# A change to a kernel

A Trainium2 kernel in raw Bass for eight cores. Each change is traced through the code before it is run; then its result is given, and at the end why.

## The inputs

From the reference program:

~~~python
kernel_name = 'mk_sandwich_d1_jaxref_1024_ff3187'
def setup_inputs(seed: int = 0):
    np.random.seed(seed)
    _w = jnp.asarray
    def _L0_attn_setup():
        import jax, jax.numpy as jnp
        import numpy as np
        B, S, H, HS, BLK = (4, 4096, 16, 1024, 64)
        D = HS // H
        key = jax.random.key(seed)
        ks = jax.random.split(key, 7)
        s = np.float32(1.0 / np.sqrt(HS))
        return {'hidden_states': jax.random.normal(ks[0], (B, S, HS), jnp.float32), 'Wq': jax.random.normal(ks[1], (HS, HS), jnp.float32) * s, 'bq': jax.random.normal(ks[2], (HS,), jnp.float32) * s, 'Wk': jax.random.normal(ks[3], (HS, HS), jnp.float32) * s, 'bk': jax.random.normal(ks[4], (HS,), jnp.float32) * s, 'Wv': jax.random.normal(ks[5], (HS, HS), jnp.float32) * s, 'bv': jax.random.normal(ks[6], (HS,), jnp.float32) * s}
    _L0_attn_in = _L0_attn_setup()
    def _L0_ffn_setup():
        import jax, jax.numpy as jnp
        import numpy as np
        DIM = 1024
        HIDDEN = 3072
        SCALE = 1.0 / 127.0
        def _dequant(w_int, dtype):
            return w_int.astype(dtype) * jnp.asarray(SCALE, dtype)
        key = jax.random.key(seed)
        k_x, k_g, k_u, k_d = jax.random.split(key, 4)
        x = jax.random.normal(k_x, (4, 2048, DIM), dtype=jnp.float32)
        w_gate = jax.random.randint(k_g, (HIDDEN, DIM), -127, 128, dtype=jnp.int32)
        w_up = jax.random.randint(k_u, (HIDDEN, DIM), -127, 128, dtype=jnp.int32)
        w_down = jax.random.randint(k_d, (DIM, HIDDEN), -127, 128, dtype=jnp.int32)
        return {'x': x, 'w_gate': w_gate, 'w_up': w_up, 'w_down': w_down}
    _L0_ffn_in = _L0_ffn_setup()
    _d = {
        "L0_attn_hidden_states": _L0_attn_in["hidden_states"],
        "L0_attn_Wq": _L0_attn_in["Wq"],
        "L0_attn_bq": _L0_attn_in["bq"],
        "L0_attn_Wk": _L0_attn_in["Wk"],
        "L0_attn_bk": _L0_attn_in["bk"],
        "L0_attn_Wv": _L0_attn_in["Wv"],
        "L0_attn_bv": _L0_attn_in["bv"],
        "L0_ffn_w_gate": _L0_ffn_in["w_gate"],
        "L0_ffn_w_up": _L0_ffn_in["w_up"],
        "L0_ffn_w_down": _L0_ffn_in["w_down"],
    }
    _x0 = _d["L0_attn_hidden_states"]
    _d["L0_attn_hidden_states"] = jax.random.normal(jax.random.fold_in(jax.random.key(seed), 1), (8, 4096, 1024), dtype=_x0.dtype)
    del _x0
    return _d
~~~

## The kernel

This version passes the check below. Parts that the changes do not touch are left out, as marked.

~~~python
import numpy as np
import concourse.bass as bass
import concourse.mybir as mybir
from concourse.bass_utils import run_bass_kernel_spmd
F32 = mybir.dt.float32
BF16 = mybir.dt.bfloat16
I32 = mybir.dt.int32
AF = mybir.ActivationFunctionType
ALU = mybir.AluOpType
S = 4096
DM = 1024
H = 16
FF = 3072
NT = S // 128
NCH = S // 512
NU = 8
NHC = FF // 128
NSLOT = NCH * NU
QSCALE = 0.125
DQ = float(np.float32(1.0 / 127.0))
S2 = DQ * DQ
EPS = 1e-5
VW = H * 65
PW = 4 * 1024
KW = 3 * 512 + 64
WHERE = {(0, 0): (2, 384), (0, 1): (2, 0), (1, 1): (2, 128), (1, 2): (3, 0),
         (2, 2): (3, 128), (2, 3): (3, 256), (3, 3): (3, 384), (3, 4): (2, 256)}
WQKV, MID, KV, PQ, TOP = 0, 49152, 98304, 147456, 172032
SLOTS = [(c, u) for c in range(NCH) for u in range(NU)]
KSEQ = [("h", 0, 0), ("h", 0, 1), ("h", 1, 0), ("h", 1, 1), ("h", 0, 2), ("h", 1, 2),
# ... lines 31 to 34 left out
K_OUT = {(a // 2 if kind == "h" else a, u): i + 1 for i, (kind, a, u) in enumerate(KSEQ)}
V_ORDER = [(0, 0), (1, 0), (2, 0), (0, 1), (1, 1), (2, 1), (3, 0), (3, 1)]
VSEQ = [(0, j, n) for n in range(2) for j in range(4)]
# ... lines 38 to 41 left out
V_OUT = {(4 * c + j, n): i + 1 for i, (c, j, n) in enumerate(VSEQ)}
UNITS = (1, 3, 0, 2)
TILES = [4 * c + j for c in (1, 2, 3, 4, 5, 6, 7, 0) for j in range(4)]
def masked_by(n):
    return 4 * (n + 1) + max(0, n + 1 - (NSLOT - NU))
def stored_by(buffer, count):
    return 16 * ((count - 1 - buffer) // 3 + 1)
class Queue:
    def __init__(self, e):
        self.e, self.seen = e, {}
    def wait_ge(self, sem, value):
        if self.seen.get(id(sem), 0) < value:
            self.e.wait_ge(sem, value)
            self.seen[id(sem)] = value
def build_nc():
    nc = bass.Bass("TRN2", target_bir_lowering=False)
    def dram_in(name, shape, dtype):
        return nc.dram_tensor(name, shape, dtype, kind="ExternalInput").ap()
# ... lines 60 to 69 left out
    out_d = nc.dram_tensor("out", [S, DM], F32, kind="ExternalOutput").ap()
    attn_d = nc.dram_tensor("attn_d", [S, DM], F32, kind="Internal").ap()
    x1_d = nc.dram_tensor("x1_d", [S, DM], F32, kind="Internal").ap()
    wgb_d = nc.dram_tensor("wgb_d", [NHC, 128, 1024], BF16, kind="Internal").ap()
    wub_d = nc.dram_tensor("wub_d", [NHC, 128, 1024], BF16, kind="Internal").ap()
    wdb_d = nc.dram_tensor("wdb_d", [NHC, 128, 1024], BF16, kind="Internal").ap()
    base = (nc.sbuf_base + 31) // 32 * 32
    def at(name, off, cols, dtype):
        return nc.alloc_sbuf_tensor_at(name, [128, cols], dtype, offset=base + off)
# ... lines 79 to 93 left out
    wst = at("wst", TOP, 4 * 1024, F32)
    gacc = at("gacc", TOP + 8192, VW, F32)
    ast = at("ast", TOP + 32768, 3 * 512, F32)
    wg_sb = at("wg_sb", WQKV, NHC * 1024, BF16)
    wu_sb = at("wu_sb", MID, NHC * 1024, BF16)
    wd_sb = at("wd_sb", KV, NHC * 1024, BF16)
    hsw = at("hsw", PQ, NHC * 512, BF16)
    x2T = at("x2T", TOP, 2 * 4096, BF16)
    xx = at("xx", TOP + 16384, 2 * DM, F32)
    attn = at("attn", TOP + 24576, DM, F32)
    xn2 = at("xn2", TOP + 28672, DM, BF16)
    sgb = at("sgb", TOP + 30720, 2 * 512, BF16)
    x1r = at("x1r", TOP + 34816, DM, F32)
    ident = at("ident_sb", TOP + 38912, 128, BF16)
    small = at("small", TOP + 39168, 184, F32)
    bqs, bk = small[:, 0:8], small[:, 8:16]
    mhalf = small[:, 16:17]
    st4 = small[:, 160:184]
    rzs = [small[:, 17 + i * 8:25 + i * 8] for i in range(3)]
    def st_(k):
        return small[:, 49 + k * 12:61 + k * 12]
    def mv_(k):
        return small[:, 109 + k * 2:111 + k * 2]
    def sc_(k, i):
        return small[:, 119 + k * 4 + i:120 + k * 4 + i]
    ps = nc.alloc_psum_tensor("ps", [128, 8 * 512], F32)
    rot, pc, psS = ps[:, 0:1024], ps[:, 1024:2048], ps[:, 2048:4096]
    gp, upp, yp = ps[:, 0:1024], ps[:, 1024:2048], ps[:, 2048:4096]
    def x_at(t):
        if t in (3, 4, 5):
            return (xx[:, 0:DM], xx[:, DM:2 * DM], attn[:])[t - 3]
        return xst[:, (t % 3) * DM:(t % 3 + 1) * DM]
    def xn_at(t):
        return xn[:, (t % 2) * DM:(t % 2 + 1) * DM]
    def xT_tile(t):
        return xTs[t // 4 % 3].rearrange("p (d k) -> p d k", d=8)[
            :, :, t % 4 * 128:(t % 4 + 1) * 128]
    def xT_bank(t):
        return psS[:, (t % 4) * 512:(t % 4 + 1) * 512].bitcast(BF16)
    def xT_sl(c, dc, lo, w):
        return xTs[c % 3][:, dc * 512 + lo:dc * 512 + lo + w]
    def rot_at(b):
        return rot[:, b * 512:(b + 1) * 512]
    def v_slot(t):
        return 10 if t == 0 else (t - 1) % 10
    def q_buf(c, u):
        o = (c * NU + u) % 2 * 512
        return qb[:, o:o + 512]
# ... lines 142 to 147 left out
    def v_tile(t, u, h):
        o = v_slot(t) * VW + (2 * u + h) * 65
        return v_sb[:, o:o + 65]
    def p_unit(c, u, i):
        o = (c * NU + u) % 2 * PW + i * 1024
        return pb[:, o:o + 1024].rearrange("p (h e) -> p h e", h=2)
    def s_bank(i):
        buf = 1 if i in (3, 2) else 0
        return psS[:, buf * 1024:(buf + 1) * 1024]
# ... lines 157 to 168 left out
    def span_of(c, i):
        return (128, 384) if i == 2 and c == 0 else (0, 512)
    w_stage = [wst[:, i * 1024:(i + 1) * 1024] for i in range(4)] + [xx[:, 0:DM], xx[:, DM:]]
    def wq_place(u):
        return u - 2 if u >= 6 else u % 4
    def xx_at(i):
        return xx[:, (i % 2) * DM:(i % 2 + 1) * DM]
    def x2T_at(n):
        return x2T[:, (n % 2) * 4096:(n % 2 + 1) * 4096]
    def ys_at(i):
        return yp[:, (i % 2) * 1024:(i % 2 + 1) * 1024]
    def half2(g):
        return slice((g % 2) * 512, (g % 2 + 1) * 512)
    def as_at(i, w):
        return ast[:, i % 3 * 512:i % 3 * 512 + w]
    def last_parts():
        ys = ys_at(NT - 1)
        return [(ys[:, 0:512], 0), (ys[:, 512:768], 512), (gp[:, 0:256], 768)]
    def sem(name):
        return nc.alloc_semaphore(name)
# ... lines 189 to 200 left out
    s_gate, s_silu, s_up, s_h = sem("s_gate"), sem("s_silu"), sem("s_up"), sem("s_h")
    s_y, s_var4, s_rstd4, s_ybias = sem("s_y"), sem("s_var4"), sem("s_rstd4"), sem("s_ybias")
    s_yn, s_yf, s_ylast = sem("s_yn"), sem("s_yf"), sem("s_ylast")
# ... lines 204 to 210 left out
    d_at, d_xx = sem("d_at"), [sem("d_xx%d" % i) for i in range(2)]
    d_x1 = [sem("d_x1%d" % i) for i in range(2)]
    d_x2T = [sem("d_x2T%d" % i) for i in range(4)]
    d_wg = [sem("d_wg%d" % i) for i in range(NHC // 2)]
    d_wd = [sem("d_wd%d" % i) for i in range(NHC // 2)]
    d_xr, d_out, d_end = sem("d_xr"), sem("d_out"), sem("d_end")
    def x_count(t):
        return 16 if t < 6 else 16 * (t // 3)
    def x_sem(t):
        return d_x[t if t < 6 else t % 3]
    def x1_count(i):
        return 16 * (i // 2 + 1)
    def wait_xT(q, t):
        if t < 8:
            q.wait_ge(s_xT, t + 1)
        else:
            q.wait_ge(d_xt[t % 4], 16 * (t // 4 - 1))
    def wk_staged(q, u):
        q.wait_ge(d_ws[u % 4], 16 * (u // 4 + 1))
    def wv_staged(q, i):
        q.wait_ge(d_ws[i % 4], 16 * (i // 4 + 3))
    def wq_staged(q, u):
        if u >= 6:
            q.wait_ge(d_ws[u - 2], 16)
        else:
            q.wait_ge(d_ws[u % 4], 16 * (u // 4 + 5))
    def tensor_program():
        te, q = nc.tensor, Queue(nc.tensor)
# ... lines 239 to 247 left out
        def transposes(t):
            q.wait_ge(s_xn, t + 1)
            q.wait_ge(s_ident, 1)
            if t >= 4:
                q.wait_ge(s_xT, t - 3)
            bank = xT_bank(t)
            for d in range(8):
                mm = te.transpose(bank[:, d * 128:(d + 1) * 128],
                                  xn_at(t)[:, d * 128:(d + 1) * 128], ident[:])
            mm.then_inc(s_tp, 1)
# ... lines 258 to 262 left out
        def k_half(p, u):
            c, h = p // 2, p % 2
            groups[1] += 1
            bank = rot_bank(s_k, groups[1])
            wk_wait(u)
            wait_xT(q, 2 * p)
            wait_xT(q, 2 * p + 1)
            for dc in range(8):
                mm = te.matmul(bank[:, 0:256], wk_sb[:, u * 1024 + dc * 128:u * 1024 + (dc + 1) * 128],
                               xT_sl(c, dc, h * 256, 256), start=(dc == 0), stop=(dc == 7))
            mm.then_inc(s_kmm, 1)
# ... lines 274 to 333 left out
        def pv(n):
            c, u = SLOTS[n]
            if n:
                q.wait_ge(s_ctx, n)
            q.wait_ge(s_p, 4 * n + 4)
            q.wait_ge(s_mask, masked_by(n))
            q.wait_ge(s_v, max(V_OUT[t, u // 4] for t in range(4 * c, 4 * c + 5)))
            j0 = 1 if c == 0 else 0
            for h in (0, 1):
# ... lines 343 to 350 left out
                for j in range(4):
                    mm = te.matmul(pc[:, h * 512 + 260:h * 512 + 325],
                                   p_unit(c, u, 0)[:, h, j * 128:(j + 1) * 128],
                                   v_tile(4 * c + 1 + j, u, h), start=(j == 0), stop=(j == 3))
            mm.then_inc(s_pv, 1)
        def gate(g):
            n, hc = g // NHC, g % NHC
            if g < 2:
                q.wait_ge(*free[g])
            else:
                q.wait_ge(s_silu, g - 1)
            for j in range(4):
                q.wait_ge(d_x2T[j], 16 * (n + 1))
            q.wait_ge(d_wg[hc // 2], 32)
            for dc in range(8):
                mm = te.matmul(gp[:, half2(g)], wg_sb[:, hc * 1024 + dc * 128:hc * 1024 + (dc + 1) * 128],
                               x2T_at(n)[:, dc * 512:(dc + 1) * 512], start=(dc == 0), stop=(dc == 7))
            mm.then_inc(s_gate, 1)
        def up(g):
            n, hc = g // NHC, g % NHC
            if g >= 2:
                q.wait_ge(s_h, g - 1)
            else:
                q.wait_ge(s_ctx, NSLOT)
            for dc in range(8):
                mm = te.matmul(upp[:, half2(g)], wu_sb[:, hc * 1024 + dc * 128:hc * 1024 + (dc + 1) * 128],
                               x2T_at(n)[:, dc * 512:(dc + 1) * 512], start=(dc == 0), stop=(dc == 7))
            mm.then_inc(s_up, 1)
        def down(i):
            n, tt = i // 4, i % 4
            if i >= 2:
                q.wait_ge(s_yf, i - 1)
            else:
                q.wait_ge(s_p, 4 * NSLOT)
            for hc in range(NHC):
                if tt == 0:
                    q.wait_ge(s_h, NHC * n + hc + 1)
                    q.wait_ge(d_wd[hc // 2], 16)
                for half in (0, 1):
                    mm = te.matmul(ys_at(i)[:, half * 512:(half + 1) * 512],
                                   hsw[:, hc * 512 + tt * 128:hc * 512 + (tt + 1) * 128],
                                   wd_sb[:, hc * DM + half * 512:hc * DM + (half + 1) * 512],
                                   start=(hc == 0), stop=(hc == NHC - 1))
            mm.then_inc(s_y, 1)
        def down_last():
            q.wait_ge(s_yf, NT - 2)
            for out, lo in last_parts():
                w = out.shape[1]
                for hc in range(NHC):
                    mm = te.matmul(out, hsw[:, hc * 512 + 384:(hc + 1) * 512],
                                   wd_sb[:, hc * DM + lo:hc * DM + lo + w],
                                   start=(hc == 0), stop=(hc == NHC - 1))
                mm.then_inc(s_ylast, 1)
        transposes(0)
        transposes(1)
        k_half(0, 0)
# ... lines 407 to 463 left out
        for n in range(NCH):
# ... lines 465 to 467 left out
                    gate(g)
                if g >= 2:
                    up(g)
            for i in range(4 * n, 4 * n + 4):
                if i == NT - 1:
                    down_last()
                else:
                    down(i)
    def vector_program():
        dv, q = nc.vector, Queue(nc.vector)
        bns = [0]
        lns = [0]
        def mean_var(k, lo, hi):
            bns[0] += 1
            dv.bn_stats(st_(k)[:, 0:6], lo)
            dv.bn_stats(st_(k)[:, 6:12], hi).then_inc(s_bn, 1)
            q.wait_ge(s_bn, bns[0])
            dv.bn_aggr(mv_(k), st_(k)).then_inc(s_mv, 1)
            q.wait_ge(s_mv, bns[0])
        def normalise(k, out, src):
            return dv.tensor_scalar(out, src, mv_(k)[:, 0:1], sc_(k, 1), ALU.subtract, ALU.mult)
# ... lines 489 to 567 left out
        def tile0_out():
            q.wait_ge(s_ctx, NSLOT)
            for i in range(2):
                to_attn(NSLOT + i, 1, 8, gacc[:, i * 520:(i + 1) * 520].rearrange(
                    "p (h t e) -> p h t e", t=1, e=65))
        def ln_b(i):
            q.wait_ge(d_at, 16 * (i + 1))
            mean_var(0, attn[:, 0:512], attn[:, 512:1024])
            dv.tensor_scalar(sc_(0, 0), mv_(0)[:, 1:2], EPS, None, ALU.add).then_inc(s_var2, 1)
# ... lines 577 to 583 left out
        def ln_d(i):
            q.wait_ge(s_x1, i + 1)
            mean_var(1, xx_at(i)[:, 0:512], xx_at(i)[:, 512:1024])
            dv.tensor_scalar(sc_(1, 0), mv_(1)[:, 1:2], EPS, None, ALU.add).then_inc(s_var3, 1)
        def ln_e(i):
            q.wait_ge(s_rstd3, i + 1)
# ... lines 590 to 593 left out
        def h_out(g):
            hc = g % NHC
            q.wait_ge(s_silu, g + 1)
            q.wait_ge(s_up, g + 1)
            dv.tensor_tensor(hsw[:, hc * 512:(hc + 1) * 512], upp[:, half2(g)],
                             sgb[:, half2(g)], ALU.mult).then_inc(s_h, 1)
        def y_out(i):
            ys = ys_at(i)
            q.wait_ge(s_y, i + 1)
            mean_var(2, ys[:, 0:512], ys[:, 512:1024])
            dv.tensor_scalar(sc_(2, 0), mv_(2)[:, 1:2], EPS / (S2 * S2), None,
                             ALU.add).then_inc(s_var4, 1)
            q.wait_ge(s_rstd4, i + 1)
            dv.scalar_tensor_tensor(sc_(2, 3), mv_(2)[:, 0:1], -1.0, sc_(2, 1),
                                    ALU.mult, ALU.mult).then_inc(s_ybias, 1)
            q.wait_ge(s_yn, i + 1)
            q.wait_ge(d_xr, 16 * (i + 1))
            dv.tensor_add(x1r[:], x1r[:], ys).then_inc(s_yf, 1)
        def y_last():
            i, xr, mv = NT - 1, xx[:, 0:DM], mv_(2)
            parts = last_parts()
            for p, (out, lo) in enumerate(parts):
                q.wait_ge(s_ylast, p + 1)
                for col in range(0, out.shape[1], 256):
                    k = (lo + col) // 256
                    dv.bn_stats(st4[:, k * 6:k * 6 + 6], out[:, col:col + 256]).then_inc(s_bn, 1)
            bns[0] += 4
            q.wait_ge(s_bn, bns[0])
            dv.bn_aggr(mv, st4).then_inc(s_mv, 1)
            q.wait_ge(s_mv, bns[0] - 3)
            dv.tensor_scalar(sc_(2, 0), mv[:, 1:2], EPS / (S2 * S2), None, ALU.add).then_inc(s_var4, 1)
            for out, _ in parts[0:2]:
                lns[0] += 1
                dv.tensor_scalar(out, out, mv[:, 0:1], None, ALU.subtract).then_inc(s_ln, 1)
            q.wait_ge(s_rstd4, i + 1)
            dv.scalar_tensor_tensor(sc_(2, 3), mv[:, 0:1], -1.0, sc_(2, 1),
                                    ALU.mult, ALU.mult).then_inc(s_ybias, 1)
            q.wait_ge(s_ln, lns[0])
            q.wait_ge(d_xx[0], 16 * (NT // 2 + 1))
            for out, lo in parts:
                cols = slice(lo, lo + out.shape[1])
                if lo < 768:
                    dv.scalar_tensor_tensor(xr[:, cols], out, sc_(2, 1), xr[:, cols],
                                            ALU.mult, ALU.add).then_inc(s_yf, 1)
                else:
                    q.wait_ge(s_yn, i + 1)
                    dv.tensor_add(xr[:, cols], xr[:, cols], out).then_inc(s_yf, 1)
        q_bank, v_bank, turn = {}, {}, [len(K_PRO)]
        for key in VSEQ[:8]:
# ... lines 643 to 705 left out
        for n in range(NCH):
            for hc in range(NHC):
                g = NHC * n + hc
                h_out(g)
                if g == 3:
                    tile0_out()
                i, step = 4 * (n + 1) + hc // 6, hc % 6
                if n + 1 < NCH and 1 <= step < 5:
                    ln_steps[step - 1](i)
            for i in range(4 * n, 4 * n + 4):
                if i == NT - 1:
                    y_last()
                else:
                    y_out(i)
    def scalar_program():
        ac, q = nc.scalar, Queue(nc.scalar)
        done = [0]
        def wk_cast(u):
            wk_staged(q, u)
            ac.activation(wk_sb[:, u * 1024:(u + 1) * 1024], w_stage[u % 4],
                          AF.Identity).then_inc(s_wka, 1)
        def wq_cast(u):
            wq_staged(q, u)
            ac.activation(wq_sb[:, u * 1024:(u + 1) * 1024], w_stage[wq_place(u)],
                          AF.Identity).then_inc(s_wq, 1)
        def xT_out(t):
            q.wait_ge(s_tp, t + 1)
            ac.activation(xT_tile(t), xT_bank(t).rearrange("p (d k) -> p d k", d=8),
                          AF.Identity).then_inc(s_xT, 1)
        def keys(out, bank, u):
            return ac.activation(out, bank, AF.Identity, bias=bk[:, u:u + 1], scale=1.0)
# ... lines 737 to 755 left out
        def exp(n, i):
            c, u = SLOTS[n]
            q.wait_ge(s_score, 4 * n + UNITS.index(i) + 1)
            lo, hi = span_of(c, i)
            ac.activation(p_unit(c, u, i)[:, :, lo:hi],
                          s_bank(i).rearrange("p (h e) -> p h e", h=2)[:, :, lo:hi],
                          AF.Exp).then_inc(s_p, 1)
        def silu(g):
            q.wait_ge(s_gate, g + 1)
            if g >= 2:
                q.wait_ge(s_h, g - 1)
            ac.activation(sgb[:, half2(g)], gp[:, half2(g)], AF.Silu, scale=DQ).then_inc(s_silu, 1)
        def y_norm(i):
            q.wait_ge(s_ybias, i + 1)
            out = last_parts()[2][0] if i == NT - 1 else ys_at(i)
            ac.activation(out, out, AF.Identity, bias=sc_(2, 3), scale=sc_(2, 1)).then_inc(s_yn, 1)
        k_bank, turn = {}, len(K_PRO)
        for i, (kind, a, u) in enumerate(K_PRO):
            if kind == "g":
                k_bank[a, u] = i % 2
        turn += 9
        for n, (c, u) in enumerate(SLOTS):
# ... lines 778 to 780 left out
            turn += (n + 1 < NSLOT) + (c + 1 < NCH) + (c == NCH - 2 and u >= 6)
        ac.dma_start(bqs, bq_d).then_inc(d_bias, 16)
        ac.dma_start(bk, bk_d).then_inc(d_bias, 16)
        q.wait_ge(s_mhalf, 1)
        ac.activation(sc_(0, 3), mhalf, AF.Exp)
# ... lines 786 to 825 left out
                wq_cast(n + 4)
        for n in range(NCH):
            for hc in range(NHC):
                silu(NHC * n + hc)
            for i in range(4 * n, 4 * n + 4):
                y_norm(i)
    def gpsimd_program():
        po, q = nc.gpsimd, Queue(nc.gpsimd)
        zeros = [0]
        own = [(s_ones, 1)]
        def power(k, var, rstd, i):
            q.wait_ge(var, i + 1)
            q.wait_ge(s_mhalf, 1)
            q.wait_ge(s_mask, zeros[0])
            own[0] = (rstd, i + 1)
            po.tensor_tensor(sc_(k, 1), sc_(k, 0), mhalf, ALU.pow).then_inc(rstd, 1)
        def mask(n, i):
            c, u = SLOTS[n]
            pg = p_unit(c, u, i)
            up, down = slice(64, 128), slice(0, 64)
            q.wait_ge(s_p, 4 * n + UNITS.index(i) + 1)
            q.wait_ge(*own[0])
            def both(rows, col):
                q.wait_ge(s_mask, zeros[0])
                zeros[0] += 1
                po.memset(pg[rows].rearrange("p h (g e) -> p h g e", g=2)[:, :, :, col:col + 64],
                          0.0).then_inc(s_mask, 1)
            def one(rows, col, w):
                q.wait_ge(s_mask, zeros[0])
                zeros[0] += 1
                po.memset(pg[rows, :, col:col + w], 0.0).then_inc(s_mask, 1)
            if i == 2 and c == 0:
                one(down, 128, 128)
# ... lines 859 to 866 left out
        def x1_store(i):
            t = TILES[i]
            q.wait_ge(s_x1, i + 1)
            po.dma_start(x1_d[t * 128:(t + 1) * 128, :], xx_at(i)).then_inc(d_x1[i % 2], 16)
        def ffn_load(i, w_sb, w_d, d):
            po.dma_start(w_sb[:, i * 2048:(i + 1) * 2048].rearrange("p (u e) -> p u e", u=2),
                         w_d[2 * i:2 * i + 2].rearrange("u p e -> p u e")).then_inc(d, 16)
        def gate_up_load(i):
            ffn_load(i, wg_sb, wgb_d, d_wg[i])
            ffn_load(i, wu_sb, wub_d, d_wg[i])
        def ln1_power(t):
            power(3 + t % 2, s_var1, s_rstd1, t)
        casts = [(w[i], wb[i]) for w, wb in ((wgT_d, wgb_d), (wuT_d, wub_d), (wdT_d, wdb_d))
                 for i in range(NHC)]
        po.memset(ident[:], 1.0).then_inc(s_id0, 1)
        q.wait_ge(s_id0, 1)
        po.affine_select(ident[:], ident[:], [[-1, 128]], ALU.is_equal, 0.0,
                         base=0, channel_multiplier=1).then_inc(s_ident, 1)
        po.memset(v_sb[:, 64:11 * VW:65], 1.0).then_inc(s_ones, 1)
        for t in range(8):
            ln1_power(t)
        for n, (c, u) in enumerate(SLOTS):
# ... lines 889 to 898 left out
            for w, wb in casts[max(n - 8, 0) * 3 // 2:max(n - 7, 0) * 3 // 2]:
                po.dma_start(wb, w).then_inc(d_cast, 16)
            if c == NCH - 1:
                q.wait_ge(d_cast, 16 * len(casts))
                q.wait_ge(s_k, len(KSEQ))
                q.wait_ge(s_vmm, len(VSEQ))
                q.wait_ge(s_qmm, 7 * NU)
                wait_xT(q, NT - 1)
                gate_up_load(u)
        q.wait_ge(s_score, 4 * NSLOT)
        q.wait_ge(s_up, 2)
        for n in range(NCH):
            for hc in range(NHC):
# ... lines 912 to 915 left out
                    x1_store(i)
                if n + 1 < NCH and step == 3:
                    power(1, s_var3, s_rstd3, i)
                if n == 0 and 2 <= hc < 6:
                    gate_up_load(hc + 6)
                elif n == 0 and 6 <= hc < 18:
                    ffn_load(hc - 6, wd_sb, wdb_d, d_wd[hc - 6])
            for i in range(4 * n, 4 * n + 4):
                power(2, s_var4, s_rstd4, i)
                if i < NT - 1:
                    t = TILES[i]
                    q.wait_ge(s_yf, i + 1)
                    po.dma_start(out_d[t * 128:(t + 1) * 128, :], x1r[:]).then_inc(d_out, 16)
    def sync_program():
        sy, q = nc.sync, Queue(nc.sync)
        def x_load(t):
            if t >= 9:
                q.wait_ge(s_xn, t - 2)
            elif t >= 6:
                q.wait_ge(s_xn, t - 5)
            sy.dma_start(x_at(t), x_in[t * 128:(t + 1) * 128, :]).then_inc(x_sem(t), 16)
        def wk_load(u):
            if u >= 4:
                q.wait_ge(s_wka, u - 3)
            sy.dma_start(w_stage[u % 4], wk_d[u]).then_inc(d_ws[u % 4], 16)
# ... lines 941 to 1003 left out
        def y_last():
            i, t = NT - 1, TILES[NT - 1]
            q.wait_ge(d_x1[1], x1_count(i))
            q.wait_ge(d_x1[0], x1_count(i - 1))
            q.wait_ge(s_xn2, NT)
            sy.dma_start(xx[:, 0:DM], x1_d[t * 128:(t + 1) * 128, :]).then_inc(d_xx[0], 16)
            for lo, hi, parts in ((0, 512, 1), (512, 1024, 3)):
                q.wait_ge(s_yf, NT - 1 + parts)
                sy.dma_start(out_d[t * 128:(t + 1) * 128, lo:hi], xx[:, lo:hi]).then_inc(d_end, 16)
# ... lines 1013 to 1062 left out
    K_PRO = KSEQ[:-6 * NU]
# ... lines 1064 to 1071 left out
    def rows(w, n):
        w = np.asarray(w).reshape(n, 128, -1, 128)
        return np.ascontiguousarray(w.transpose(0, 3, 2, 1)).reshape(n, 128, -1)
# ... lines 1075 to 1090 left out
~~~

## The check

Each version is built for the chip and then run in the instruction-level simulator with its race detector on. The run must end, and the outputs must be finite and agree with the reference within bounds. A version can fail by a data race, a semaphore race, a deadlock, NaN or inf, wrong values, a read of memory that it has not written, or a refusal by the build. The simulator fills memory that was never written with NaN and refuses most reads of bytes that still belong to an earlier tile.

## Change 1, to the kernel above

~~~diff
--- before.py
+++ after.py
@@ -42,6 +42,16 @@
 V_OUT = {(4 * c + j, n): i + 1 for i, (c, j, n) in enumerate(VSEQ)}
 UNITS = (1, 3, 0, 2)
 TILES = [4 * c + j for c in (1, 2, 3, 4, 5, 6, 7, 0) for j in range(4)]
+RING = 6
+STREAM = [("gate" if kind == 0 else "up", hc) for hc in range(NHC) for kind in (0, 1)
+          if kind == 0 or hc % 4 == 3]
+UP_KEPT = [hc for hc in range(NHC) if hc % 4 != 3]
+HK = NHC // 2
+PAIRS = NT // 2 - 1
+M3, M4, M1, M5, M2, M7, M6 = range(1, 8)
+HS1, HS5, HS2, HS7, HS6 = range(1, 6)
+W11, W12, W21, W22, WS1, WS6, WS7 = range(7)
+W_SLICES = 4
 def masked_by(n):
     return 4 * (n + 1) + max(0, n + 1 - (NSLOT - NU))
 def stored_by(buffer, count):
@@ -94,28 +104,34 @@
     wst = at("wst", TOP, 4 * 1024, F32)
     gacc = at("gacc", TOP + 8192, VW, F32)
     ast = at("ast", TOP + 32768, 3 * 512, F32)
-    wg_sb = at("wg_sb", WQKV, NHC * 1024, BF16)
-    wu_sb = at("wu_sb", MID, NHC * 1024, BF16)
-    wd_sb = at("wd_sb", KV, NHC * 1024, BF16)
+    ring = at("ring", WQKV, RING * 1024, BF16)
+    wu_sb = at("wu_sb", WQKV + RING * 2048, len(UP_KEPT) * 1024, BF16)
+    wd_sb = at("wd_sb", MID, 7 * HK * 512, BF16)
+    hx = at("hx", KV + 36864, 3 * HK * 128, BF16)
+    cT = at("cT", KV + 46080, 512, F32)
     hsw = at("hsw", PQ, NHC * 512, BF16)
     x2T = at("x2T", TOP, 2 * 4096, BF16)
     xx = at("xx", TOP + 16384, 2 * DM, F32)
     attn = at("attn", TOP + 24576, DM, F32)
     xn2 = at("xn2", TOP + 28672, DM, BF16)
     sgb = at("sgb", TOP + 30720, 2 * 512, BF16)
+    cs = at("cs", TOP + 32768, 512, F32)
     x1r = at("x1r", TOP + 34816, DM, F32)
     ident = at("ident_sb", TOP + 38912, 128, BF16)
-    small = at("small", TOP + 39168, 184, F32)
+    small = at("small", TOP + 39168, 202, F32)
     bqs, bk = small[:, 0:8], small[:, 8:16]
     mhalf = small[:, 16:17]
     st4 = small[:, 160:184]
     rzs = [small[:, 17 + i * 8:25 + i * 8] for i in range(3)]
     def st_(k):
-        return small[:, 49 + k * 12:61 + k * 12]
+        return small[:, 184:196] if k == 5 else small[:, 49 + k * 12:61 + k * 12]
     def mv_(k):
-        return small[:, 109 + k * 2:111 + k * 2]
+        return small[:, 196:198] if k == 5 else small[:, 109 + k * 2:111 + k * 2]
     def sc_(k, i):
-        return small[:, 119 + k * 4 + i:120 + k * 4 + i]
+        o = 198 + i if k == 5 else 119 + k * 4 + i
+        return small[:, o:o + 1]
+    def yk(i):
+        return 5 if i % 2 else 2
     ps = nc.alloc_psum_tensor("ps", [128, 8 * 512], F32)
     rot, pc, psS = ps[:, 0:1024], ps[:, 1024:2048], ps[:, 2048:4096]
     gp, upp, yp = ps[:, 0:1024], ps[:, 1024:2048], ps[:, 2048:4096]
@@ -176,7 +192,31 @@
     def x2T_at(n):
         return x2T[:, (n % 2) * 4096:(n % 2 + 1) * 4096]
     def ys_at(i):
-        return yp[:, (i % 2) * 1024:(i % 2 + 1) * 1024]
+        return ps[:, i % 4 * 1024:(i % 4 + 1) * 1024]
+    def c_bank(P, row, col):
+        o = P % 2 * 2048 + row * 1024 + col * 512
+        return ps[:, o:o + 512]
+    def h_at(hc, tile):
+        return hsw[:, hc * 512 + tile * 128:hc * 512 + (tile + 1) * 128]
+    def h_rows(lo, hi, tile):
+        return hsw[:, lo * 512:hi * 512].rearrange("p (k t) -> p k t", k=hi - lo)[
+            :, :, tile * 128:(tile + 1) * 128]
+    def hx_at(s, k):
+        return hx[:, (s * HK + k) * 128:(s * HK + k + 1) * 128]
+    def hx_rows(s, lo, hi):
+        return hx[:, (s * HK + lo) * 128:(s * HK + hi) * 128].rearrange(
+            "p (k t) -> p k t", k=hi - lo)
+    def w_at(b, k, lo=0, hi=512):
+        return wd_sb[:, (b * HK + k) * 512 + lo:(b * HK + k) * 512 + hi]
+    def w_rows(b, lo, hi):
+        return wd_sb[:, (b * HK + lo) * 512:(b * HK + hi) * 512]
+    def ring_at(k):
+        return ring[:, k % RING * 1024:(k % RING + 1) * 1024]
+    def stream_index(kind, g):
+        return g // NHC * len(STREAM) + STREAM.index((kind, g % NHC))
+    def hs_count(P, s, part=1):
+        n, p = P // 2, P % 2
+        return 15 * n + s + (10 if p else 5 * part)
     def half2(g):
         return slice((g % 2) * 512, (g % 2 + 1) * 512)
     def as_at(i, w):
@@ -211,8 +251,13 @@
     d_at, d_xx = sem("d_at"), [sem("d_xx%d" % i) for i in range(2)]
     d_x1 = [sem("d_x1%d" % i) for i in range(2)]
     d_x2T = [sem("d_x2T%d" % i) for i in range(4)]
-    d_wg = [sem("d_wg%d" % i) for i in range(NHC // 2)]
-    d_wd = [sem("d_wd%d" % i) for i in range(NHC // 2)]
+    d_fill = [sem("d_fill%d" % i) for i in range(RING)]
+    d_ring = [sem("d_ring%d" % i) for i in range(RING)]
+    d_wu = [sem("d_wu%d" % i) for i in range(len(UP_KEPT) // 2)]
+    d_wd = [sem("d_wd%d" % i) for i in range(4)]
+    s_ws, s_hs, s_m = sem("s_ws"), sem("s_hs"), sem("s_m")
+    s_s3, s_s34, s_t, s_u = sem("s_s3"), sem("s_s34"), sem("s_t"), sem("s_u")
+    s_w, s_c11, s_c22 = sem("s_w"), sem("s_c11"), sem("s_c22")
     d_xr, d_out, d_end = sem("d_xr"), sem("d_out"), sem("d_end")
     def x_count(t):
         return 16 if t < 6 else 16 * (t // 3)
@@ -353,17 +398,26 @@
                                    p_unit(c, u, 0)[:, h, j * 128:(j + 1) * 128],
                                    v_tile(4 * c + 1 + j, u, h), start=(j == 0), stop=(j == 3))
             mm.then_inc(s_pv, 1)
+        def streamed(kind, g):
+            k = stream_index(kind, g)
+            if k < RING:
+                q.wait_ge(d_fill[k], 16)
+            else:
+                q.wait_ge(d_ring[k % RING], 16 * (k // RING))
+            return ring_at(k)
         def gate(g):
             n, hc = g // NHC, g % NHC
             if g < 2:
                 q.wait_ge(*free[g])
             else:
                 q.wait_ge(s_silu, g - 1)
+            if n and hc < 2:
+                q.wait_ge(s_yf, 4 * n - 2)
             for j in range(4):
                 q.wait_ge(d_x2T[j], 16 * (n + 1))
-            q.wait_ge(d_wg[hc // 2], 32)
+            w = streamed("gate", g)
             for dc in range(8):
-                mm = te.matmul(gp[:, half2(g)], wg_sb[:, hc * 1024 + dc * 128:hc * 1024 + (dc + 1) * 128],
+                mm = te.matmul(gp[:, half2(g)], w[:, dc * 128:(dc + 1) * 128],
                                x2T_at(n)[:, dc * 512:(dc + 1) * 512], start=(dc == 0), stop=(dc == 7))
             mm.then_inc(s_gate, 1)
         def up(g):
@@ -372,35 +426,91 @@
                 q.wait_ge(s_h, g - 1)
             else:
                 q.wait_ge(s_ctx, NSLOT)
+            if hc % 4 == 3:
+                w = streamed("up", g)
+            else:
+                r = UP_KEPT.index(hc)
+                q.wait_ge(d_wu[r // 2], 16)
+                w = wu_sb[:, r * 1024:(r + 1) * 1024]
             for dc in range(8):
-                mm = te.matmul(upp[:, half2(g)], wu_sb[:, hc * 1024 + dc * 128:hc * 1024 + (dc + 1) * 128],
+                mm = te.matmul(upp[:, half2(g)], w[:, dc * 128:(dc + 1) * 128],
                                x2T_at(n)[:, dc * 512:(dc + 1) * 512], start=(dc == 0), stop=(dc == 7))
             mm.then_inc(s_up, 1)
-        def down(i):
-            n, tt = i // 4, i % 4
-            if i >= 2:
-                q.wait_ge(s_yf, i - 1)
-            else:
+        def down_pair(P):
+            n, p = P // 2, P % 2
+            ta, tb = 2 * p, 2 * p + 1
+            c11, c12 = c_bank(P, 0, 0), c_bank(P, 0, 1)
+            c21, c22 = c_bank(P, 1, 0), c_bank(P, 1, 1)
+            if p == 0:
+                q.wait_ge(s_silu, NHC * (n + 1))
+            elif n == 0:
                 q.wait_ge(s_p, 4 * NSLOT)
-            for hc in range(NHC):
-                if tt == 0:
-                    q.wait_ge(s_h, NHC * n + hc + 1)
-                    q.wait_ge(d_wd[hc // 2], 16)
-                for half in (0, 1):
-                    mm = te.matmul(ys_at(i)[:, half * 512:(half + 1) * 512],
-                                   hsw[:, hc * 512 + tt * 128:hc * 512 + (tt + 1) * 128],
-                                   wd_sb[:, hc * DM + half * 512:hc * DM + (half + 1) * 512],
-                                   start=(hc == 0), stop=(hc == NHC - 1))
-            mm.then_inc(s_y, 1)
-        def down_last():
-            q.wait_ge(s_yf, NT - 2)
+            else:
+                q.wait_ge(s_yf, 4 * n)
+            if P == 0:
+                q.wait_ge(s_ws, 5 * W_SLICES)
+            for k in range(HK):
+                mm = te.matmul(c12, h_at(k, ta), w_at(W12, k), start=(k == 0), stop=(k == HK - 1),
+                               skip_group_check=True)
+            mm.then_inc(s_m, 1)
+            for k in range(HK):
+                q.wait_ge(s_h, NHC * (n + 1) - (k < HK - 1))
+                mm = te.matmul(c21, h_at(HK + k, tb), w_at(W21, k), start=(k == 0), stop=(k == HK - 1),
+                               skip_group_check=True)
+            mm.then_inc(s_m, 1)
+            q.wait_ge(s_hs, hs_count(P, HS1))
+            for k in range(HK):
+                mm = te.matmul(c11, hx_at(0, k), w_at(WS1, k), start=(k == 0), stop=(k == HK - 1),
+                               skip_group_check=True)
+            mm.then_inc(s_m, 1)
+            q.wait_ge(s_hs, hs_count(P, HS5))
+            q.wait_ge(s_s3, P + 1)
+            for k in range(HK):
+                mm = te.matmul(c12, hx_at(1, k), w_at(W22, k), start=False, stop=(k == HK - 1),
+                               skip_group_check=True)
+            mm.then_inc(s_m, 1)
+            q.wait_ge(s_hs, hs_count(P, HS2))
+            q.wait_ge(s_s34, P + 1)
+            for k in range(HK):
+                mm = te.matmul(c21, hx_at(2, k), w_at(W11, k), start=False, stop=(k == HK - 1),
+                               skip_group_check=True)
+            mm.then_inc(s_m, 1)
+            q.wait_ge(s_hs, hs_count(P, HS7))
+            q.wait_ge(s_t, P + 1)
+            for k in range(HK):
+                mm = te.matmul(c11, h_at(HK + k, ta), w_at(WS7, k), start=False, stop=(k == HK - 1),
+                               skip_group_check=True)
+            mm.then_inc(s_m, 1)
+            q.wait_ge(s_hs, hs_count(P, HS6))
+            for k in range(HK):
+                mm = te.matmul(c22, h_at(k, tb), w_at(WS6, k), start=(k == 0), stop=(k == HK - 1),
+                               skip_group_check=True)
+            mm.then_inc(s_m, 1)
+        def down_part(out, tile, s, lo, hi):
+            if lo < 512:
+                for k in range(HK):
+                    te.matmul(out, h_at(HK + k, tile), w_at(W21, k, lo, hi), start=(k == 0), stop=False)
+                for k in range(HK):
+                    mm = te.matmul(out, hx_at(s, k), w_at(W11, k, lo, hi),
+                                   start=False, stop=(k == HK - 1))
+            else:
+                for k in range(HK):
+                    te.matmul(out, h_at(k, tile), w_at(W12, k, lo - 512, hi - 512),
+                              start=(k == 0), stop=False)
+                for k in range(HK):
+                    mm = te.matmul(out, hx_at(s, k), w_at(W22, k, lo - 512, hi - 512),
+                                   start=False, stop=(k == HK - 1))
+            return mm
+        def down_last_pair():
+            ys = ys_at(NT - 2)
+            q.wait_ge(s_yf, NT - 4)
+            q.wait_ge(s_hs, hs_count(PAIRS, HS5))
+            down_part(ys[:, 0:512], 2, 1, 0, 512)
+            down_part(ys[:, 512:1024], 2, 1, 512, 1024).then_inc(s_y, 1)
             for out, lo in last_parts():
-                w = out.shape[1]
-                for hc in range(NHC):
-                    mm = te.matmul(out, hsw[:, hc * 512 + 384:(hc + 1) * 512],
-                                   wd_sb[:, hc * DM + lo:hc * DM + lo + w],
-                                   start=(hc == 0), stop=(hc == NHC - 1))
-                mm.then_inc(s_ylast, 1)
+                if lo == 768:
+                    q.wait_ge(s_yf, NT - 2)
+                down_part(out, 3, 0, lo, lo + out.shape[1]).then_inc(s_ylast, 1)
         transposes(0)
         transposes(1)
         k_half(0, 0)
@@ -468,11 +578,11 @@
                     gate(g)
                 if g >= 2:
                     up(g)
-            for i in range(4 * n, 4 * n + 4):
-                if i == NT - 1:
-                    down_last()
-                else:
-                    down(i)
+            down_pair(2 * n)
+            if n + 1 < NCH:
+                down_pair(2 * n + 1)
+            else:
+                down_last_pair()
     def vector_program():
         dv, q = nc.vector, Queue(nc.vector)
         bns = [0]
@@ -597,20 +707,84 @@
             q.wait_ge(s_up, g + 1)
             dv.tensor_tensor(hsw[:, hc * 512:(hc + 1) * 512], upp[:, half2(g)],
                              sgb[:, half2(g)], ALU.mult).then_inc(s_h, 1)
-        def y_out(i):
-            ys = ys_at(i)
-            q.wait_ge(s_y, i + 1)
-            mean_var(2, ys[:, 0:512], ys[:, 512:1024])
-            dv.tensor_scalar(sc_(2, 0), mv_(2)[:, 1:2], EPS / (S2 * S2), None,
+        def w_sum(x):
+            b, lo = x // W_SLICES, x % W_SLICES * (HK // W_SLICES)
+            out, one, two, op = ((WS6, W11, W12, ALU.add), (WS1, W11, W22, ALU.add),
+                                 (W12, W12, W22, ALU.subtract), (WS7, W21, W22, ALU.add),
+                                 (W21, W21, W11, ALU.subtract))[b]
+            q.wait_ge(d_wd[one], 32)
+            q.wait_ge(d_wd[two], 32)
+            hi = lo + HK // W_SLICES
+            dv.tensor_tensor(w_rows(out, lo, hi), w_rows(one, lo, hi), w_rows(two, lo, hi),
+                             op).then_inc(s_ws, 1)
+        def h_sum(P, s, lo, hi):
+            ta, tb = P % 2 * 2, P % 2 * 2 + 1
+            h11, h21 = h_rows(lo, hi, ta), h_rows(lo, hi, tb)
+            h12, h22 = h_rows(HK + lo, HK + hi, ta), h_rows(HK + lo, HK + hi, tb)
+            q.wait_ge(s_h, NHC * (P // 2) + HK + hi)
+            if s == HS1:
+                q.wait_ge(s_m, 7 * (P - 1) + M1)
+                op = dv.tensor_tensor(hx_rows(0, lo, hi), h11, h22, ALU.add)
+            elif s == HS5:
+                q.wait_ge(s_m, 7 * (P - 1) + M5)
+                op = dv.tensor_tensor(hx_rows(1, lo, hi), h11, h12, ALU.add)
+            elif s == HS2:
+                q.wait_ge(s_m, 7 * (P - 1) + M2)
+                op = dv.tensor_tensor(hx_rows(2, lo, hi), h21, h22, ALU.add)
+            elif s == HS7:
+                op = dv.tensor_tensor(h12, h12, h22, ALU.subtract)
+            else:
+                op = dv.tensor_tensor(h21, h21, h11, ALU.subtract)
+            op.then_inc(s_hs, 1)
+        def h_sum_last(s):
+            q.wait_ge(s_m, 7 * (PAIRS - 1) + (M1 if s == 0 else M5))
+            dv.tensor_tensor(hx_rows(s, 0, HK), h_rows(0, HK, 3 - s), h_rows(HK, NHC, 3 - s),
+                             ALU.add).then_inc(s_hs, 1)
+        def c_s34(P):
+            q.wait_ge(s_s3, P + 1)
+            q.wait_ge(s_m, 7 * P + M4)
+            dv.tensor_tensor(cs[:], c_bank(P, 1, 0), cs[:], ALU.add).then_inc(s_s34, 1)
+        def c_t(P):
+            q.wait_ge(s_s34, P + 1)
+            q.wait_ge(s_m, 7 * P + M1)
+            dv.tensor_tensor(cT[:], c_bank(P, 0, 0), cs[:], ALU.add).then_inc(s_t, 1)
+        def c_u(P):
+            q.wait_ge(s_m, 7 * P + M5)
+            dv.tensor_tensor(cs[:], cs[:], c_bank(P, 0, 1), ALU.subtract).then_inc(s_u, 1)
+        def c_w(P):
+            q.wait_ge(s_t, P + 1)
+            q.wait_ge(s_m, 7 * P + M2)
+            dv.tensor_tensor(cT[:], cT[:], c_bank(P, 1, 0), ALU.subtract).then_inc(s_w, 1)
+        def c_11(P):
+            q.wait_ge(s_u, P + 1)
+            q.wait_ge(s_m, 7 * P + M7)
+            dv.tensor_tensor(c_bank(P, 0, 0), c_bank(P, 0, 0), cs[:], ALU.add).then_inc(s_c11, 1)
+        def c_22(P):
+            q.wait_ge(s_w, P + 1)
+            q.wait_ge(s_m, 7 * P + M6)
+            dv.tensor_tensor(c_bank(P, 1, 1), c_bank(P, 1, 1), cT[:], ALU.add).then_inc(s_c22, 1)
+        def y_stats(i):
+            ys, k = ys_at(i), yk(i)
+            if i == NT - 2:
+                q.wait_ge(s_y, 1)
+            elif i % 2:
+                q.wait_ge(s_c22, i // 2 + 1)
+            else:
+                q.wait_ge(s_c11, i // 2 + 1)
+            mean_var(k, ys[:, 0:512], ys[:, 512:1024])
+            dv.tensor_scalar(sc_(k, 0), mv_(k)[:, 1:2], EPS / (S2 * S2), None,
                              ALU.add).then_inc(s_var4, 1)
+        def y_bias(i):
+            k = yk(i)
             q.wait_ge(s_rstd4, i + 1)
-            dv.scalar_tensor_tensor(sc_(2, 3), mv_(2)[:, 0:1], -1.0, sc_(2, 1),
+            dv.scalar_tensor_tensor(sc_(k, 3), mv_(k)[:, 0:1], -1.0, sc_(k, 1),
                                     ALU.mult, ALU.mult).then_inc(s_ybias, 1)
+        def y_add(i):
             q.wait_ge(s_yn, i + 1)
             q.wait_ge(d_xr, 16 * (i + 1))
-            dv.tensor_add(x1r[:], x1r[:], ys).then_inc(s_yf, 1)
+            dv.tensor_add(x1r[:], x1r[:], ys_at(i)).then_inc(s_yf, 1)
         def y_last():
-            i, xr, mv = NT - 1, xx[:, 0:DM], mv_(2)
+            i, xr, mv = NT - 1, xx[:, 0:DM], mv_(yk(NT - 1))
             parts = last_parts()
             for p, (out, lo) in enumerate(parts):
                 q.wait_ge(s_ylast, p + 1)
@@ -621,19 +795,19 @@
             q.wait_ge(s_bn, bns[0])
             dv.bn_aggr(mv, st4).then_inc(s_mv, 1)
             q.wait_ge(s_mv, bns[0] - 3)
-            dv.tensor_scalar(sc_(2, 0), mv[:, 1:2], EPS / (S2 * S2), None, ALU.add).then_inc(s_var4, 1)
+            dv.tensor_scalar(sc_(yk(NT - 1), 0), mv[:, 1:2], EPS / (S2 * S2), None, ALU.add).then_inc(s_var4, 1)
             for out, _ in parts[0:2]:
                 lns[0] += 1
                 dv.tensor_scalar(out, out, mv[:, 0:1], None, ALU.subtract).then_inc(s_ln, 1)
             q.wait_ge(s_rstd4, i + 1)
-            dv.scalar_tensor_tensor(sc_(2, 3), mv[:, 0:1], -1.0, sc_(2, 1),
+            dv.scalar_tensor_tensor(sc_(yk(NT - 1), 3), mv[:, 0:1], -1.0, sc_(yk(NT - 1), 1),
                                     ALU.mult, ALU.mult).then_inc(s_ybias, 1)
             q.wait_ge(s_ln, lns[0])
             q.wait_ge(d_xx[0], 16 * (NT // 2 + 1))
             for out, lo in parts:
                 cols = slice(lo, lo + out.shape[1])
                 if lo < 768:
-                    dv.scalar_tensor_tensor(xr[:, cols], out, sc_(2, 1), xr[:, cols],
+                    dv.scalar_tensor_tensor(xr[:, cols], out, sc_(yk(NT - 1), 1), xr[:, cols],
                                             ALU.mult, ALU.add).then_inc(s_yf, 1)
                 else:
                     q.wait_ge(s_yn, i + 1)
@@ -706,20 +880,67 @@
         for n in range(NCH):
             for hc in range(NHC):
                 g = NHC * n + hc
+                if n and hc == 0:
+                    y_add(4 * n - 2)
+                    y_bias(4 * n - 1)
                 h_out(g)
                 if g == 3:
                     tile0_out()
                 i, step = 4 * (n + 1) + hc // 6, hc % 6
                 if n + 1 < NCH and 1 <= step < 5:
                     ln_steps[step - 1](i)
-            for i in range(4 * n, 4 * n + 4):
-                if i == NT - 1:
-                    y_last()
-                else:
-                    y_out(i)
+                if n and hc == 2:
+                    y_add(4 * n - 1)
+                if n == 0 and 3 <= hc < 3 + 5 * W_SLICES:
+                    w_sum(hc - 3)
+                if hc >= NHC - 6 and hc < NHC - 1:
+                    h_sum(2 * n, hc - (NHC - 6) + HS1, 0, HK // 2)
+            P, i = 2 * n, 4 * n
+            for s in (HS1, HS5, HS2, HS7, HS6):
+                h_sum(P, s, HK // 2, HK)
+            c_s34(P)
+            c_t(P)
+            if n + 1 < NCH:
+                h_sum(P + 1, HS1, 0, HK)
+                c_u(P)
+                h_sum(P + 1, HS5, 0, HK)
+                c_w(P)
+                h_sum(P + 1, HS2, 0, HK)
+                h_sum(P + 1, HS7, 0, HK)
+                h_sum(P + 1, HS6, 0, HK)
+            else:
+                h_sum_last(0)
+                c_u(P)
+                h_sum_last(1)
+                c_w(P)
+            c_11(P)
+            y_stats(i)
+            c_22(P)
+            y_bias(i)
+            y_stats(i + 1)
+            y_add(i)
+            y_bias(i + 1)
+            if n + 1 < NCH:
+                c_s34(P + 1)
+                c_t(P + 1)
+                c_u(P + 1)
+                y_add(i + 1)
+                c_w(P + 1)
+                c_11(P + 1)
+                y_stats(i + 2)
+                c_22(P + 1)
+                y_bias(i + 2)
+                y_stats(i + 3)
+            else:
+                y_add(i + 1)
+                y_stats(i + 2)
+                y_bias(i + 2)
+                y_add(i + 2)
+                y_last()
     def scalar_program():
         ac, q = nc.scalar, Queue(nc.scalar)
         done = [0]
+        loads = [RING]
         def wk_cast(u):
             wk_staged(q, u)
             ac.activation(wk_sb[:, u * 1024:(u + 1) * 1024], w_stage[u % 4],
@@ -765,10 +986,21 @@
             if g >= 2:
                 q.wait_ge(s_h, g - 1)
             ac.activation(sgb[:, half2(g)], gp[:, half2(g)], AF.Silu, scale=DQ).then_inc(s_silu, 1)
+            while loads[0] < min(stream_index("gate", g) + RING + 1, NCH * len(STREAM)):
+                k = loads[0]
+                kind, hc = STREAM[k % len(STREAM)]
+                ac.dma_start(ring_at(k), (wgb_d if kind == "gate" else wub_d)[hc]
+                             ).then_inc(d_ring[k % RING], 16)
+                loads[0] += 1
+        def s3(P):
+            q.wait_ge(s_m, 7 * P + M3)
+            if P:
+                q.wait_ge(s_c11, P)
+            ac.activation(cs[:], c_bank(P, 0, 1), AF.Identity).then_inc(s_s3, 1)
         def y_norm(i):
             q.wait_ge(s_ybias, i + 1)
-            out = last_parts()[2][0] if i == NT - 1 else ys_at(i)
-            ac.activation(out, out, AF.Identity, bias=sc_(2, 3), scale=sc_(2, 1)).then_inc(s_yn, 1)
+            out, k = last_parts()[2][0] if i == NT - 1 else ys_at(i), yk(i)
+            ac.activation(out, out, AF.Identity, bias=sc_(k, 3), scale=sc_(k, 1)).then_inc(s_yn, 1)
         k_bank, turn = {}, len(K_PRO)
         for i, (kind, a, u) in enumerate(K_PRO):
             if kind == "g":
@@ -826,9 +1058,16 @@
                 wq_cast(n + 4)
         for n in range(NCH):
             for hc in range(NHC):
+                if n and hc < 2:
+                    y_norm(4 * n - 2 + hc)
                 silu(NHC * n + hc)
-            for i in range(4 * n, 4 * n + 4):
-                y_norm(i)
+            s3(2 * n)
+            y_norm(4 * n)
+            if n + 1 < NCH:
+                s3(2 * n + 1)
+            y_norm(4 * n + 1)
+        y_norm(NT - 2)
+        y_norm(NT - 1)
     def gpsimd_program():
         po, q = nc.gpsimd, Queue(nc.gpsimd)
         zeros = [0]
@@ -868,12 +1107,23 @@
             t = TILES[i]
             q.wait_ge(s_x1, i + 1)
             po.dma_start(x1_d[t * 128:(t + 1) * 128, :], xx_at(i)).then_inc(d_x1[i % 2], 16)
-        def ffn_load(i, w_sb, w_d, d):
-            po.dma_start(w_sb[:, i * 2048:(i + 1) * 2048].rearrange("p (u e) -> p u e", u=2),
-                         w_d[2 * i:2 * i + 2].rearrange("u p e -> p u e")).then_inc(d, 16)
-        def gate_up_load(i):
-            ffn_load(i, wg_sb, wgb_d, d_wg[i])
-            ffn_load(i, wu_sb, wub_d, d_wg[i])
+        def ring_load(k):
+            kind, hc = STREAM[k]
+            po.dma_start(ring_at(k), (wgb_d if kind == "gate" else wub_d)[hc]).then_inc(d_fill[k], 16)
+        def up_load(r):
+            one, two = UP_KEPT[2 * r:2 * r + 2]
+            po.dma_start(wu_sb[:, r * 2048:(r + 1) * 2048].rearrange("p (u e) -> p u e", u=2),
+                         wub_d[one:two + 1:two - one].rearrange("u p e -> p u e")
+                         ).then_inc(d_wu[r], 16)
+        def down_load(b, half):
+            row, col, lo = b // 2, b % 2, half * (HK // 2)
+            po.dma_start(w_rows(b, lo, lo + HK // 2).rearrange("p (u e) -> p u e", e=512),
+                         wdb_d[row * HK + lo:row * HK + lo + HK // 2][:, :, col * 512:(col + 1) * 512]
+                         .rearrange("u p e -> p u e")).then_inc(d_wd[b], 16)
+        def out_store(i):
+            t = TILES[i]
+            q.wait_ge(s_yf, i + 1)
+            po.dma_start(out_d[t * 128:(t + 1) * 128, :], x1r[:]).then_inc(d_out, 16)
         def ln1_power(t):
             power(3 + t % 2, s_var1, s_rstd1, t)
         casts = [(w[i], wb[i]) for w, wb in ((wgT_d, wgb_d), (wuT_d, wub_d), (wdT_d, wdb_d))
@@ -904,7 +1154,12 @@
                 q.wait_ge(s_vmm, len(VSEQ))
                 q.wait_ge(s_qmm, 7 * NU)
                 wait_xT(q, NT - 1)
-                gate_up_load(u)
+                if u < RING:
+                    ring_load(u)
+                if u < 5:
+                    up_load(u)
+                if u >= 4:
+                    down_load(u // 2 - 2, u % 2)
         q.wait_ge(s_score, 4 * NSLOT)
         q.wait_ge(s_up, 2)
         for n in range(NCH):
@@ -916,16 +1171,23 @@
                     x1_store(i)
                 if n + 1 < NCH and step == 3:
                     power(1, s_var3, s_rstd3, i)
+                if n and hc == 2:
+                    out_store(4 * n - 1)
                 if n == 0 and 2 <= hc < 6:
-                    gate_up_load(hc + 6)
-                elif n == 0 and 6 <= hc < 18:
-                    ffn_load(hc - 6, wd_sb, wdb_d, d_wd[hc - 6])
-            for i in range(4 * n, 4 * n + 4):
-                power(2, s_var4, s_rstd4, i)
-                if i < NT - 1:
-                    t = TILES[i]
-                    q.wait_ge(s_yf, i + 1)
-                    po.dma_start(out_d[t * 128:(t + 1) * 128, :], x1r[:]).then_inc(d_out, 16)
+                    up_load(hc + 3)
+                    down_load(hc // 2 + 1, hc % 2)
+            i = 4 * n
+            power(yk(i), s_var4, s_rstd4, i)
+            power(yk(i + 1), s_var4, s_rstd4, i + 1)
+            out_store(i)
+            out_store(i + 1)
+            power(yk(i + 2), s_var4, s_rstd4, i + 2)
+            if n + 1 < NCH:
+                power(yk(i + 3), s_var4, s_rstd4, i + 3)
+                out_store(i + 2)
+            else:
+                out_store(i + 2)
+                power(yk(i + 3), s_var4, s_rstd4, i + 3)
     def sync_program():
         sy, q = nc.sync, Queue(nc.sync)
         def x_load(t):
~~~

### Trace

1. Hunks in order.
 - Constants: `RING`, `STREAM`, `UP_KEPT`, `HK=12`, `PAIRS=15`, product order `M3..M6`, sum order `HS1..HS6`, weight blocks.
 - SBUF: `ring`, `wu_sb`, `wd_sb` (7 blocks), `hx`, `cT` and `cs` are placed; `small` grows to 202; `k == 5` statistics are added.
 - PSUM: `ys_at` rotates over four bank pairs; `c_bank` is new.
 - Semaphores: `d_fill`, `d_ring`, `d_wu`, `d_wd[4]`, `s_ws`, `s_hs`, `s_m` and seven for the combines.
 - Tensor: streamed gate/up, `down_pair`, `down_last_pair`.
 - Vector: `w_sum`, `h_sum`, `c_*`, and a split `y_out`.
 - Scalar: ring DMAs in `silu`, `s3`, moved `y_norm`.
 - GpSimd: new loads, `out_store`, reordered powers.

2. Space. `ring` 0..12288; `wu_sb` adds 18*2048=36864, ending at 49152=MID. `wd_sb` is 7*12*1024=86016, ending at 135168=KV+36864, where `hx` starts; 9216 more gives 144384=KV+46080, where `cT` starts; it ends at 146432, under PQ=147456. `cs` is TOP+32768..34816, ending where `x1r` starts. `small` ends at TOP+39168+808, that is 212008 plus `base`. Against about 208 KiB this leaves under 1,000 bytes; growth is 72 bytes, and the value of `base` is not printed. Indices 184..195, 196..197 and 198..201 fit in 202.

3. Algebra. Blocks load with `row, col = b // 2, b % 2`, so 0..3 are W11, W12, W21, W22. `w_sum` gives WS6=W11+W12, WS1=W11+W22, W12-=W22, WS7=W21+W22, W21-=W11; each in-place step follows the sums that need the old block. c12=M3+M5, c21=M4+M2. `cs`=M3, then M3+M4; `cT`=M1+M3+M4; `c_u` leaves M4-M5; `c_w` leaves M1+M3-M2. Thus c11=M1+M7+M4-M5 and c22=M6+M1+M3-M2, which is Strassen. Weight sums are integers within ±254, exact in bf16. `down_part` gives h2(W21-W11)+(h1+h2)W11, correct too.

4. Counts. `s_m` rises M3,M4,M1,M5,M2,M7,M6, matching 1..7. `s_hs`: an even pair has five half sums at hc 18..22 and five after, an odd pair five; `hs_count(0, HS1)`=6, `hs_count(1, HS1)`=11, `hs_count(2, HS1)`=21. The last: 15*7+2+10=117=105+10+2 increments. All agree.

5. Is hsw complete for the early sums? At hc=18, `h_sum(.., 0, 6)` waits 24n+18: rows 0..5 and 12..17 are written. The second half waits 24n+24. M4 waits 24n+23 for k<11, reading rows 12..22, and 24n+24 for row 23. The PE reads h12, which HS7 overwrites, only in M7 after the HS7 count. The next chunk's `h_out` waits `s_up`, and matmuls complete in program order, as the Trainium skill states for TensorE, so old down matmuls are over.

6. PSUM banks. M3 targets gp half 1 after `s_silu` 24(n+1). M4 targets upp half 0, whose last user is hc=22, done at `s_h` 24n+23. M6 targets upp half 1 later. M5 waits `s_s3`, M2 waits `s_s34`, M7 waits `s_t`: each reader is out before the bank is written again. Each `c_bank` is a whole bank with one `start=True`, so the later `start=False` products add; the Trainium skill's PSUM page says the bits remain until the next first matmul there. Every DVE combine has one PSUM input and fp32 output, which is legal.

7. Bank reuse across chunks. `gate` for hc<2 waits `s_yf >= 4n-2`, so tiles 4n-4 and 4n-3 have left gp and upp. The odd pair waits `s_yf >= 4n`, covering yp. For P=1 it is `s_p` 256. Last pair: `s_yf` 28 frees yp; the part in gp waits 30, after tiles 28 and 29.

8. Combine buffers. `s3(P)` waits `s_c11 >= P`, the last reader of `cs`. `c_t`, `c_11`, `c_w` and `c_22` wait on the semaphores of their DVE producers. `hx` reuse waits M1, M5 and M2 of the previous pair; for P=0 the value is not positive and no wait is issued. Closed by `q.wait_ge(s_c11, P)` and the `s_m` waits.

9. Ring. 30 entries per chunk. `silu(g)` admits k up to index(gate,g)+6, whose slot was held by index at most that of gate(g). `silu` has waited `s_gate` g+1, and PE completes in order, so an `up` listed earlier is over where gate(g) follows up(g-1), which `gate(g)` / `up(g)` shows. Entry 6 waits `d_ring[0]` 16, entry 12 waits 32, entry 239 waits 16*39. up(7) is index 9, admitted by silu(3). DRAM casts are ordered through `d_cast`, then `d_fill`, then the PE.

10. Early loads over live attention memory. Old code wrote WQKV and MID 0..32768 during the last chunk under the same waits. New `up_load(0..4)` ends at 12288+20480=32768; blocks 0 and 1 end at MID+24576. The rest follows `s_score` and `s_up`. KV is written by `w_sum` only after `h_out(3)` waited `s_up` 4, behind `s_ctx` NSLOT. `w_sum` waits 32 per block, two DMAs each; x=4 at hc=7 needs W22, issued by GpSimd at hc=5, which needs only DVE steps up to hc=4. PE waits `s_ws` 20.

11. Deadlock, chunk n. DVE `c_s34(P)` needs `s3`, issued after silu(23). h sums of P+1 need only M1, M5 and M2 of P. `y_bias(i)` needs power(i), next on GpSimd; power(i+1) needs `y_stats(i+1)`, which precedes `y_add(i)`. `out_store(i+1)` precedes power(i+2), and DVE does `y_add(i+1)` before `y_stats(i+2)`. `y_add(4n-2)` comes at hc=0 before `h_out`; ACT does y_norm(4n-2) before silu. gate(24n) needs only `s_yf` 4n-2, given in the previous tail. y_norm(4n-1) follows one silu and needs `y_bias` at hc=0. `out_store(4n-1)` at hc=2 matches `y_add` at hc=2. The last chunk ends with out_store(30), then power(31), in DVE order. `y_load` is left out; with the passing order of one store then one load it is compatible. No cycle appears.

12. Statistics. k alternates 2 and 5. power(i+2) overwrites `sc_(2,1)` after `y_stats(i+2)`, which follows `y_add(i)`, which waited `s_yn` i+1. The same holds for k=5 through `y_add(i+1)`.

13. Who last used the bytes of `cs`? They are buffer 0 of `ast`. If `as_at` is indexed by slot, tile0 slots 64 and 65 use buffers 1 and 2, and slot 63 uses 0. Its store is read by a DMA, and `s3(0)` writes there. s3(0) follows M3, hence up(23), hence `s_h` 22, hence `ln_b(7)` at hc=19 and `d_at` 128. Whether the queue that issues that load has waited for slot 63's store is in left-out lines (ctx_store, ln_load, y_load). The printed lines neither show the wait nor its absence, so this stays open, with no failure shown.

14. Weighing. Algebra, counts, banks, ring and queue order all close. Two residual doubts remain: the `cs`/`ast` overlap under the race detector, and extra bf16 rounding of the h sums, which is modest before the final normalisation. The riskiest fully printed access is M5 accumulating into c12 while `s3` copies M3, closed by `q.wait_ge(s_s3, P + 1)`. The forecast is a pass; a data race on `cs` would be the next likeliest result.

Verdict before the run: it passes the check (chance of passing: 66 in 100).

### Result

The version passed the check. It also gave the right result on a Trainium2 chip.

## Why change 1 passed

A near version failed with a data race:

~~~text
PsumBankConflict: PSUM bank conflict (core 0): PE WRITE(ps) and the earlier DVE READ(ps) both use PSUM bank 2, partitions 0-31, and nothing orders them: the earlier instruction is DVE instruction #778 and engine PE is only synchronized with DVE instructions through #772.
Prior Instruction I-12582 : DVE TensorTensor out=[dt.bfloat16@hsw_68_set+11264:[[12288, 128], [1, 512]]] in=[dt.float32@ps_set+1024:[[4096, 128], [1, 512]], dt.bfloat16@sgb_73_set:[[1024, 128], [1, 512]]] op=AluOpType.mult  update:S[s_h]++1
[cut]
~~~

From that version to this one:

~~~diff
--- before.py
+++ after.py
@@ -455,5 +455,5 @@
             mm.then_inc(s_m, 1)
             for k in range(HK):
-                q.wait_ge(s_h, NHC * n + HK + k + 1)
+                q.wait_ge(s_h, NHC * (n + 1) - (k < HK - 1))
                 mm = te.matmul(c21, h_at(HK + k, tb), w_at(W21, k), start=(k == 0), stop=(k == HK - 1),
                                skip_group_check=True)
~~~

The place most likely to break is the first product of an even pair into banks that gate and up have just used. For even P, `c_bank(P, 1, 0)` is columns 1024 to 1535 of `ps`, bank 2, which is also `upp[:, half2(g)]` for even g. Its last reader in a chunk's gate and up phase is `h_out` at hc = 22, which raises `s_h` to 24n+23. M4 now begins after `q.wait_ge(s_h, NHC * (n + 1) - (k < HK - 1))`, that is 24n+23, then 24n+24 for k = 11.

The near version waited `NHC * n + HK + k + 1`: 24n+13 at k = 0. Those waits cover the hsw rows M4 reads, but the one at k = 0, where M4 first writes the bank, adds nothing to the `s_h` 24n+22 already awaited by `up` at hc = 23. Its message names the pair: PE writing bank 2, and the DVE multiply with output `hsw_68_set+11264`; 11264 = 22*512, so hc = 22.

The deciding rule, in the message and in the Trainium skill's PSUM page, is that two engines must not use one bank and quadrant unordered. The other three banks are kept by `q.wait_ge(s_silu, NHC * (n + 1))` for M3 and M1, and by `s_h` 24n+24 ahead of M6. The simulator and the chip both ran this version correctly.

The trace in hindsight. The forecast was right. Step 6 decided it: "M4 targets upp half 0, whose last user is hc=22, done at `s_h` 24n+23" is exactly the order the near version lacked, and step 5 had read the wait as 24n+23 and 24n+24. Step 14 called M5 against `s3` the riskiest fully printed access; that access is closed too, though the near failure lay at M4. The pass leaves no reported race on `cs` over `ast`, the doubt of step 13, and the bf16 h sums of step 14 stay within the bounds. Steps 11 and 13 rested partly on left-out `y_load`, `ctx_store` and `ln_load`."}

To carry over. When a matmul is moved into a PSUM bank that another phase used, check its wait against the last reader of that bank as well as against the producer of the operands it reads.
